# A change to a kernel

A Trainium2 kernel in raw Bass. Each change is traced through the code before it is run; then its result is given, and at the end why.

## The inputs

From the reference program:

~~~python
kernel_name = 'mk_conv_attn_hybrid_d2_conv_nchw512_r2_9337fd'
~~~

The reference program's inputs, by name, type and shape:

~~~text
x: float32 [4, 256, 32, 32]
L0_conv_gn_weight: float32 [256]
L0_conv_gn_bias: float32 [256]
L0_conv_qkv_w: float32 [768, 256]
L0_conv_qkv_b: float32 [768]
L0_conv_out_w: float32 [256, 256]
L0_conv_out_b: float32 [256]
L1_attn_qW1: float32 [256, 256]
L1_attn_qW2: float32 [256, 256]
L1_attn_kW1: float32 [256, 256]
L1_attn_kW2: float32 [256, 256]
L1_attn_vW1: float32 [256, 256]
L1_attn_vW2: float32 [256, 256]
L1_attn_aWq: float32 [256, 256]
L1_attn_aWk: float32 [256, 256]
L1_attn_aWv: float32 [256, 256]
L1_attn_Wout: float32 [256, 256]
L1_ffn_gate_w: float32 [256, 8]
L1_ffn_w1: float32 [8, 256, 1024]
L1_ffn_b1: float32 [8, 1024]
L1_ffn_w2: float32 [8, 1024, 256]
L1_ffn_b2: float32 [8, 256]
L1_ffn_ln_g: float32 [256]
L1_ffn_ln_b: float32 [256]
~~~

## The kernel

This version passes the check below. Parts that the changes do not touch are left out, as marked.

~~~python
from contextlib import ExitStack
import concourse.bass as bass
from concourse import mybir
P = 128
ALU = mybir.AluOpType
ACT = mybir.ActivationFunctionType
AXX = mybir.AxisListType.X
F32 = mybir.dt.float32
F32R = mybir.dt.float32r
I32 = mybir.dt.int32
PASSES = ((0, 0), (0, 1), (1, 0))
Q1, K1, V1, AQ, AK, SQ, VO, VA, QA, KA, VB = range(11)
DIRECT = 5
def at(turn, per_turn, n):
    return turn * per_turn + n
def hybrid_block_kernel(nc, x, q_w, k_w, v_w, oT, q_b, v_b, out_b, gn, W1, W2T, a_qk, a_vT, Wout,
                        gate_w, w1, b1, w2, b2, ln_g, ln_b, out):
    B, C, T = x.shape
    KC = C // P
    NT = T // P
    HALF = 512
    NH = T // HALF
    TOK = B * T
    TILES = TOK // P
    E = gate_w.shape[1]
    FF = w1.shape[2]
    FC = FF // P
    GROUP = C // 32
    STEP = 256
    SUB = STEP // P
    STEPS = TOK * 2 // STEP + E
    COLS = STEPS * SUB
# ... lines 33 to 37 left out
    acc_d = nc.dram_tensor("acc_rows", (TOK, C), F32, kind="Internal").ap()
    xf_d = nc.dram_tensor("xf_rows", (TOK, C), F32, kind="Internal").ap()
# ... lines 40 to 43 left out
    ctx = ExitStack()
    with ctx:
        def psum(name, cols):
            return ctx.enter_context(nc.psum_tensor(name, [P, cols], F32))
        def sem(name):
            return ctx.enter_context(nc.semaphore(name))
        def sb(name, shape, dt=F32, scope=ctx):
            return scope.enter_context(nc.sbuf_tensor(name, shape, dt))
        ps = psum("ps", 8 * 512)
        def bank(n, cols=512, count=1):
            return ps[:, n * 512:(n - 1 + count) * 512 + cols]
        ident = sb("ident", [P, P])
        ones = sb("ones", [P, P])
        same_group = sb("same_group", [P, P])
# ... lines 58 to 63 stand in the diff
        wh = bs("wh", [P, VB + 1, KC, C], F32R)
        wl = bs("wl", [P, VB + 1, KC, C], F32R)
# ... lines 66 to 69 left out
        g_row = bs("g_row", [P, C])
        b_row = bs("b_row", [P, C])
        gate_sb = bs("gate_sb", [P, KC, E])
        xn = bs("xn", [P, KC, T])
        xs = [bs(f"xs{i}", [P, KC, T], F32R) for i in range(2)]
        qs = [bs(f"qs{i}", [P, KC, T], F32R) for i in range(2)]
        ks = [bs(f"ks{i}", [P, KC, T], F32R) for i in range(2)]
        tok = bs("tok", [P, NT, C])
        prob = bs("prob", [P, 2, T])
        pr = [bs(f"pr{i}", [P, 2, T], F32R) for i in range(2)]
# ... lines 80 to 97 left out
        tl_eps = bs("tl_eps", [P, 2, NT])
        tl_r = bs("tl_r", [P, 2, NT])
        tl_mr = bs("tl_mr", [P, 2, NT])
        tl_nb = bs("tl_nb", [P, 2, NT])
        xf = bs("xf", [P, NT, C])
        xfT = bs("xfT", [P, KC, T])
        spare = bs("spare", [P, 1])
        here = ExitStack()
        raw = sb("raw", [P, 14, KC * C], F32, here)
        raw_vo = sb("raw_vo", [P, KC * C], F32, here)
        vb_wide = sb("vb_wide", [P, KC, P], F32, here)
        vb_col = sb("vb_col", [P, KC], F32, here)
        here.close()
        us = [[sb(f"us{n}{i}", [P, KC, T], F32R, here) for i in range(2)] for n in range(2)]
        here.close()
        x2 = sb("x2", [P, NT, C], F32, here)
        r_out = sb("r_out", [P, NT, C], F32, here)
        between = sb("between", [P, NT, C], F32, here)
        tn = sb("tn", [P, NT, C], F32, here)
        here.close()
        hold_r1 = sb("hold_r1", [P, 8192], F32, batch_scope)
        vs = [sb(f"vs{i}", [P, NT, C], F32R, here) for i in range(2)]
        here.close()
        v32 = sb("v32", [P, NT, C], F32, here)
        vk = [sb(f"vk{i}", [P, 2, C], F32R, here) for i in range(2)]
        here.close()
        hold_r2 = sb("hold_r2", [P, 4096], F32, batch_scope)
        batch_scope.close()
        route_scope = ExitStack()
        def rs(name, shape, dt=F32):
            return sb(name, shape, dt, route_scope)
        expert_of = ctx.enter_context(nc.sbuf_tensor("expert_of", [P, STEPS], I32))
        fresh = ctx.enter_context(nc.sbuf_tensor("fresh", [P, STEPS], I32))
        gather_at = sb("gather_at", [P, COLS], I32)
        scatter_at = sb("scatter_at", [P, COLS], I32)
        slot_w = sb("slot_w", [P, COLS])
# ... lines 134 to 149 stand in the diff
        cnt_i = rs("cnt_i", [P, E], I32)
        cnt_s = rs("cnt_s", [P, E], I32)
        need = rs("need", [P, E])
        ends_t = [rs(f"ends{i}", [P, E]) for i in range(2)]
# ... lines 154 to 169 stand in the diff
        at_m = rs("at_m", [P, COLS])
        route_scope.close()
        ex_scope = ExitStack()
        def es(name, shape, dt=F32):
            return sb(name, shape, dt, ex_scope)
# ... lines 175 to 186 left out
        now_g = es("now_g", [P, 2, SUB], I32)
        now_s = es("now_s", [P, 2, SUB], I32)
        ex_scope.close()
        rows = sb("rows", [P, 2, 4, C], F32, ex_scope)
        cols_out = sb("cols_out", [P, 2, KC, HALF], F32, ex_scope)
        ex_scope.close()
        S = {}
        def signal(name):
            S[name] = sem(name)
            return S[name]
# ... lines 197 to 227 left out
        tn_tok = signal("tn_tok")
# ... lines 229 to 233 left out
        r_dve = signal("r_dve")
# ... lines 235 to 243 left out
        tl_out = signal("tl_out")
        tl_own = signal("tl_own")
        x2_done = signal("x2_done")
        xf_norm = signal("xf_norm")
        r_ready = signal("r_ready")
        xf_ready = signal("xf_ready")
# ... lines 250 to 255 left out
        own = signal("own")
# ... lines 257 to 259 left out
        pool_end = signal("pool_end")
        sp_end = signal("sp_end")
# ... lines 262 to 268 stand in the diff
        own_r = signal("own_r")
        w1_in = [signal(f"w1_in{n}") for n in range(2)]
# ... lines 271 to 290 left out
        r_in = [signal(f"r_in{n}") for n in range(2)]
        o_mm = signal("o_mm")
# ... lines 293 to 313 stand in the diff
        HI_AT = (3, 4, 6, 7, 8, 9)
        block = ctx.enter_context(nc.Block())
# ... lines 316 to 322 left out
        def _(sp):
# ... lines 324 to 334 left out
            with nc.allow_non_contiguous_dma(reason="rows read by every partition"):
                sp.dma_start(o_row[:, :], out_b.to_broadcast((P, C))).then_inc(wa_in, 16)
# ... lines 337 to 339 left out
            with nc.allow_non_contiguous_dma(reason="rows read by every partition"):
                sp.dma_start(g_row[:, :], ln_g.to_broadcast((P, C))).then_inc(wb_in, 16)
                sp.dma_start(b_row[:, :], ln_b.to_broadcast((P, C))).then_inc(wb_in, 16)
# ... lines 343 to 354 left out
            def rows_of(b):
# ... lines 356 to 358 left out
                sp.wait_ge(xf_ready, at(b, 2, 2))
                sp.sem_inc(sp_held, 1)
                sp.dma_start(xf_t[:, bass.ds(b * NT, NT), :], xf[:, :, :]).then_inc(xf_out, 16)
# ... lines 362 to 367 left out
            sp.wait_ge(tok_out, B * 16)
            sp.wait_ge(xf_out, B * 16)
# ... lines 370 to 372 left out
            def expert_load(s, n, u, first):
# ... lines 374 to 403 left out
                sp.dma_start(b2t[:, n, :], b2[bass.ds(e, 1), :].to_broadcast((P, C))).then_inc(b_in[n], 16)
# ... lines 405 to 427 left out
        def _(pool):
# ... lines 429 to 441 left out
            wide = same_group[:, :].rearrange("p (g c) -> p g c", c=GROUP)
            make(g.affine_select(out=wide, in_=wide, compare_op=ALU.is_ge, fill=0.0,
                                 base=0, pattern=[[-GROUP, P // GROUP], [0, GROUP]], channel_multiplier=1))
            pool.wait_ge(c_made, made[0])
            make(g.affine_select(out=wide, in_=wide, compare_op=ALU.is_ge, fill=0.0, base=GROUP - 1,
                                 pattern=[[GROUP, P // GROUP], [0, GROUP]], channel_multiplier=-1))
            assert made[0] == CONSTANTS
# ... lines 449 to 452 left out
                rsqrt(gn_r[:, :], gn_var[:, :]).then_inc(gn_pow_out, 1)
            def first_norm(b, i):
# ... lines 455 to 461 stand in the diff
                    ins.then_inc(tl_own, 1)
                    pool.wait_ge(tl_own, at(b, TL_OWN, n[0]))
                def scale(which, h):
                    c = slice(4 * h, 4 * h + 4)
                    pool.wait_ge(tl_in, at(b, 4, 2 * which + h + 1))
                    own_step(rsqrt(tl_r[:, which, c], tl_eps[:, which, c]))
                    own_step(g.tensor_tensor(tl_mr[:, which, c], tl_mv[:, which, c, 0], tl_r[:, which, c], ALU.mult))
                    g.tensor_tensor(tl_nb[:, which, c], tl_mr[:, which, c], minus_one[:, 0:4],
                                    ALU.mult).then_inc(tl_out, 1)
                def stream(h):
                    c = slice(4 * h, 4 * h + 4)
                    pool.wait_ge(x2_done, at(b, 2, h + 1))
                    g.tensor_tensor(r_out[:, c, :], tok[:, c, :], x2[:, c, :], ALU.add).then_inc(r_ready, 1)
                def affine(h):
                    c = slice(4 * h, 4 * h + 4)
                    pool.wait_ge(xf_norm, at(b, 2, h + 1))
                    own_step(g.tensor_tensor(xf[:, c, :], xf[:, c, :],
                                             g_row[:, :].unsqueeze(1).to_broadcast((P, 4, C)), ALU.mult))
                    g.tensor_tensor(xf[:, c, :], xf[:, c, :],
                                    b_row[:, :].unsqueeze(1).to_broadcast((P, 4, C)), ALU.add).then_inc(xf_ready, 1)
                scale(0, 0)
# ... lines 483 to 500 stand in the diff
            group_norm(0)
            image(0, True, False)
# ... lines 503 to 510 stand in the diff
            g.iota(number_i[:, :], pattern=[[P, TILES]], base=1, channel_multiplier=1).then_inc(num_done, 1)
            g.affine_select(out=before[:, :], in_=ones[:, :], compare_op=ALU.is_gt, fill=0.0,
                            base=0, pattern=[[1, P]], channel_multiplier=-1).then_inc(num_done, 1)
# ... lines 514 to 519 stand in the diff
                    pool.wait_ge(xt_mm, at(s, 1, -1))
                    pool.sem_inc(pool_held, 1)
# ... lines 522 to 528 left out
            def scatter(s, n, first):
# ... lines 530 to 535 left out
                for h in range(SUB):
                    g.indirect_dma_start(out=acc_d, out_offset=bass.IndirectOffsetOnAxis(
                        ap=now_s[:, n, h:h + 1], axis=0), in_=y_w[:, n, h, :], in_offset=None,
                        bounds_check=TOK - 1, oob_is_err=False, compute_op=ALU.add).then_inc(added, 16)
# ... lines 540 to 548 left out
            def split_w2(s, n, u):
# ... lines 550 to 552 left out
                for f in range(4, 8):
                    pool.wait_ge(ws_act, at(s, 8, f + 1))
                    c = slice((2 * (f - 4)) * C, (2 * (f - 4) + 2) * C)
                    g.tensor_tensor(w2s[n][1][:, :, :].rearrange("p f c -> p (f c)")[:, c], w2r[:, n, c],
                                    w2s[n][0][:, :, :].rearrange("p f c -> p (f c)")[:, c].bitcast(F32),
                                    ALU.subtract).then_inc(ws_pool, 1)
# ... lines 559 to 576 left out
        def _(act):
# ... lines 578 to 587 left out
            def norm_hi(b, k):
                act.wait_ge(xn_done, at(b, KC, k + 1))
                a.copy(xs[0][:, k, :], xn[:, k, :]).then_inc(xn_hi, 1)
            def tail_norm(b, which, h):
                src, dst, ready = ((tok, x2, x2_done), (x2, xf, xf_norm))[which]
                act.wait_ge(tl_out, at(b, 4, 2 * which + h + 1))
                for j in range(4 * h, 4 * h + 4):
                    ins = a.activation(dst[:, j, :], src[:, j, :], ACT.Identity,
                                       bias=tl_nb[:, which, j:j + 1], scale=tl_r[:, which, j:j + 1])
                ins.then_inc(ready, 1)
# ... lines 598 to 601 left out
            def image(b, first, last):
# ... lines 603 to 614 left out
                def exp1(i):
# ... lines 616 to 618 left out
                    a.activation(prob[:, i % 2, :], bank(2 * (i % 2), count=2), ACT.Exp,
# ... lines 620 to 628 left out
                           bank(2 * h, count=2).rearrange("p (k t) -> p k t", k=KC)).then_inc(tn_hi, 1)
                if first:
# ... lines 631 to 638 stand in the diff
                if first:
# ... lines 640 to 656 stand in the diff
                for gi, (kind, o, n, m) in enumerate(R):
                    w(r_mm, RG, gi + 1)
                    src = bank(R_BANKS[gi % 4])
                    if kind == "u":
                        if n_u >= 2:
                            prior = [j for j in range(gi) if R[j][0] == "u"][-2]
# ... lines 663 to 665 left out
                    elif kind == "p":
# ... lines 667 to 669 left out
                    if gi == TN_AT - 1:
                        hi_tn(1)
                    if not first and gi in (GATE_AT, GATE_AT + 1):
                        gate_columns(b - 1, gi - GATE_AT)
                def exp2(i):
# ... lines 675 to 677 left out
                    a.activation(prob[:, i % 2, :], bank(2 * (i % 2), count=2), ACT.Exp,
# ... lines 679 to 683 left out
                    a.copy(pr[0][:, i % 2, :], prob[:, i % 2, :]).then_inc(p2_hi, 1)
# ... lines 685 to 692 stand in the diff
                norm_hi(0, k)
            image(0, True, False)
            with act.Fori(1, B - 1) as b:
                image(b, False, False)
            image(B - 1, False, True)
            act.wait_ge(xf_out, (B - 1) * 16)
            for which in range(2):
                for h in range(2):
                    tail_norm(B - 1, which, h)
            for h in range(2):
                gate_columns(B - 1, h)
# ... lines 704 to 710 stand in the diff
                if f < 4:
# ... lines 712 to 724 left out
                c = slice((f % 4) * 512, (f % 4 + 1) * 512)
# ... lines 726 to 783 left out
        def route(dve, v):
            done = [0]
            def step(ins):
                done[0] += 1
# ... lines 788 to 821 stand in the diff
            step(v.tensor_copy(prefix[0][:, 1:TILES, :], tile_n[:, 0:TILES - 1, :]))
            src, d = 0, 1
            while d < TILES:
                settle()
                step(v.tensor_copy(prefix[1 - src][:, 0:d, :], prefix[src][:, 0:d, :]))
                step(v.tensor_tensor(prefix[1 - src][:, d:, :], prefix[src][:, d:, :],
                                     prefix[src][:, :TILES - d, :], ALU.add))
                src, d = 1 - src, 2 * d
            settle()
            step(v.tensor_tensor(cnt_f[:, :], prefix[src][:, TILES - 1, :], tile_n[:, TILES - 1, :], ALU.add))
            settle()
            step(v.tensor_scalar(cnt_i[:, :], cnt_f[:, :], float(STEP - 1), None, ALU.add))
            settle()
            shift = STEP.bit_length() - 1
            step(v.tensor_single_scalar(cnt_s[:, :], cnt_i[:, :], shift, ALU.logical_shift_right))
# ... lines 837 to 841 left out
            while d < E:
                settle()
                step(v.tensor_copy(ends_t[1 - es_][:, 0:d], ends_t[es_][:, 0:d]))
                step(v.tensor_tensor(ends_t[1 - es_][:, d:], ends_t[es_][:, d:], ends_t[es_][:, :E - d], ALU.add))
                es_, d = 1 - es_, 2 * d
            settle()
            step(v.tensor_tensor(base[:, :], ends_t[es_][:, :], need[:, :], ALU.subtract))
            settle()
            step(v.tensor_scalar(base[:, :], base[:, :], float(STEP), None, ALU.mult))
            step(v.tensor_tensor(past[:, :, :], iota[:, 0:STEPS].unsqueeze(2).to_broadcast((P, STEPS, E)),
                                 ends_t[es_][:, :].unsqueeze(1).to_broadcast((P, STEPS, E)), ALU.is_ge))
            settle()
            step(v.tensor_reduce(expert_f[:, :], past[:, :, :], AXX, ALU.add))
            settle()
            v.tensor_scalar(expert_of[:, :], expert_f[:, :], float(E - 1), None, ALU.min).then_inc(tables, 1)
# ... lines 857 to 859 left out
            rank = bank(0, TILES * E).rearrange("p (t e) -> p t e", e=E)
            step(v.tensor_tensor(slot_all[:, :, :], rank, prefix[src][:, :, :], ALU.add))
# ... lines 862 to 890 stand in the diff
            settle()
            step(v.tensor_scalar(gather_at[:, :], at_f[:, :], 0.0, None, ALU.max))
            step(v.tensor_scalar(at_m[:, :], at_f[:, :], 0.0, float(SKIP), ALU.is_lt, ALU.mult))
            settle()
            v.tensor_tensor(scatter_at[:, :], at_f[:, :], at_m[:, :], ALU.add).then_inc(tables, 1)
        @block.vector
        def _(dve):
# ... lines 898 to 900 left out
            def step(ins):
                count[0] += 1
                ins.then_inc(own, 1)
            def settle():
                dve.wait_ge(own, before_turn[0] + count[0])
# ... lines 906 to 910 left out
            def first_block_weights():
                dve.wait_ge(c_made, CONSTANTS)
                dve.wait_ge(wa_in, A_IN)
                for k in range(KC):
                    v.tensor_scalar(vb_wide[:, k, :], ones[:, :], vb_col[:, k:k + 1], None,
                                    ALU.mult).then_inc(vb_ready, 1)
            def folded_lo(n):
                dve.wait_ge(w_hi, HI_AT[n])
                v.tensor_tensor(flat_l[:, FOLDS[n], :], bank(FOLD_BANK[n]), flat_h[:, FOLDS[n], :].bitcast(F32),
                                ALU.subtract).then_inc(w_lo, 1)
            def group_stats(b, at_bank, part):
# ... lines 922 to 932 left out
                elif part == 1:
# ... lines 934 to 939 left out
                    v.tensor_tensor(gn_d2[:, :], gn_d[:, :], gn_d[:, :], ALU.mult).then_inc(gn_stat, 1)
                elif part == 2:
                    w(gn_mm, 2, 2)
                    v.scalar_tensor_tensor(gn_var[:, :], bank(at_bank)[:, 8:8 + KC], GN_EPS, gn_avg[:, :, 1],
                                           ALU.add, ALU.add).then_inc(gn_pow_in, 1)
# ... lines 945 to 952 left out
            def group_apply(b, k):
                v.tensor_scalar(xn[:, k, :], xn[:, k, :], gn_s[:, k:k + 1], gn_t[:, k:k + 1],
                                ALU.mult, ALU.add).then_inc(xn_done, 1)
            def group_lo(b, k):
                dve.wait_ge(xn_hi, at(b, KC, k + 1))
                v.tensor_tensor(xs[1][:, k, :], xn[:, k, :], xs[0][:, k, :].bitcast(F32),
                                ALU.subtract).then_inc(xn_lo, 1)
# ... lines 960 to 965 left out
            def tail_stats(b, which, h):
                if which:
                    dve.wait_ge(x2_done, at(b, 2, h + 1))
                else:
                    dve.wait_ge(added2, at(b, 1, 1))
                src = (tok, x2)[which]
                c = range(4 * h, 4 * h + 4)
                for i in c:
                    step(v.bn_stats(tl_bn[:, which, i, :], src[:, i, :]))
                settle_aggr()
                for i in c:
                    step(v.bn_aggr(tl_mv[:, which, i, :], tl_bn[:, which, i, :]))
                settle()
                v.tensor_scalar(tl_eps[:, which, 4 * h:4 * h + 4], tl_mv[:, which, 4 * h:4 * h + 4, 1], LN_EPS,
                                None, ALU.add).then_inc(tl_in, 1)
# ... lines 981 to 984 left out
            def image(b, first, last):
                def w(s, per, n):
                    dve.wait_ge(s, at(b, per, n))
                def project_lo(gi):
                    w(pj_hi, PJ, gi + 1)
                    if gi < 4:
                        n, m = gi // 2, gi % 2
                        c = slice(n * HALF, (n + 1) * HALF)
                        v.scalar_tensor_tensor(qs[1][:, m, c], bank(gi), s_bias[:, m:m + 1],
                                               qs[0][:, m, c].bitcast(F32),
                                               ALU.add, ALU.subtract).then_inc(pj_lo, 1)
                    else:
                        j = gi - 4
                        v.tensor_tensor(vs[1][:, 2 * j:2 * j + 2, :].rearrange("p j c -> p (j c)"),
                                        bank(gi),
                                        vs[0][:, 2 * j:2 * j + 2, :].rearrange("p j c -> p (j c)").bitcast(F32),
                                        ALU.subtract).then_inc(pj_lo, 1)
# ... lines 1002 to 1005 left out
                def lo1(i):
                    w(pt_hi, NT, i + 1)
                    v.tensor_tensor(pr[1][:, i % 2, :], bank(4, count=2), pr[0][:, i % 2, :].bitcast(F32),
                                    ALU.subtract).then_inc(pt_lo, 1)
                    step(v.reciprocal(row_inv[:, i:i + 1], row_sum[:, i:i + 1]))
                def out1(i):
# ... lines 1012 to 1016 left out
                    v.scalar_tensor_tensor(tok[:, i, :], bank(6 + i % 2)[:, 0:C], row_inv[:, i:i + 1],
                                           tok[:, i, :], ALU.mult, ALU.add).then_inc(t_done, 1)
# ... lines 1019 to 1023 left out
                    v.tensor_scalar(ln_eps[:, i:i + 1], ln_mv[:, i, 1:2], LN_EPS, None,
                                    ALU.add).then_inc(ln_in, 1)
                def norm1(i):
                    w(ln_out, NT, i + 1)
                    v.tensor_scalar(tn[:, i, :], tok[:, i, :], ln_mv[:, i, 0:1], ln_r[:, i:i + 1],
                                    ALU.subtract, ALU.mult).then_inc(tn_tok, 1)
                def lo_tn(h):
                    w(tn_hi, 2, h + 1)
                    c = slice(h * HALF, (h + 1) * HALF)
                    v.tensor_tensor(xs[1][:, :, c], bank(2 * h, count=2).rearrange("p (k t) -> p k t", k=KC),
                                    xs[0][:, :, c].bitcast(F32), ALU.subtract).then_inc(tn_lo, 1)
                project_lo(0)
                project_lo(1)
                if not first:
                    tail_add(b - 1)
# ... lines 1039 to 1053 stand in the diff
                                    flat_h[:, 0:DIRECT, :].bitcast(F32), ALU.subtract).then_inc(w_lo, 1)
                    for n in range(2, len(FOLDS)):
                        folded_lo(n)
                for i in range(NT):
                    lo1(i)
                    if i + 2 < NT:
                        max1(i + 2)
                    if i >= 1:
# ... lines 1062 to 1069 stand in the diff
                out1(NT - 1)
                norm1(NT - 1)
                if not first:
                    w(xf_ready, 2, 0)
                    w(tok_out, 16, 0)
                n_u = 0
                for gi, (kind, o, n, m) in enumerate(R):
                    if kind != "v":
                        w(r_act, RG, gi + 1)
                    c = slice(n * HALF, (n + 1) * HALF)
                    if kind == "u":
# ... lines 1081 to 1083 left out
                        v.tensor_tensor(dst[1][:, m, c], prob[:, n_u % 2, 0:HALF], dst[0][:, m, c].bitcast(F32),
                                        ALU.subtract).then_inc(r_dve, 1)
                        n_u += 1
                    elif kind == "p":
                        v.tensor_tensor((qs, ks)[o][1][:, m, c], bank(R_BANKS[gi % 4]),
                                        (qs, ks)[o][0][:, m, c].bitcast(F32), ALU.subtract).then_inc(r_dve, 1)
# ... lines 1090 to 1101 left out
                def lo2(i):
                    w(p2_hi, NT, i + 1)
                    v.tensor_tensor(pr[1][:, i % 2, :], prob[:, i % 2, :], pr[0][:, i % 2, :].bitcast(F32),
                                    ALU.subtract).then_inc(p2_lo, 1)
                def values2(i):
# ... lines 1107 to 1111 left out
                    step(v.tensor_scalar(vk[0][:, i % 2, :], v32[:, i, :], row_inv[:, i:i + 1], None, ALU.mult))
                    settle()
                    v.scalar_tensor_tensor(vk[1][:, i % 2, :], v32[:, i, :], row_inv[:, i:i + 1],
                                           vk[0][:, i % 2, :].bitcast(F32), ALU.mult,
                                           ALU.subtract).then_inc(v2_done, 1)
# ... lines 1117 to 1119 left out
                for i in range(NT):
                    values2(i)
                    lo2(i)
                    if i + 2 < NT:
                        max2(i + 2)
# ... lines 1125 to 1132 stand in the diff
            group_stats(0, 3, 2)
            group_stats(0, 3, 3)
# ... lines 1135 to 1141 left out
            v.tensor_tensor(o_row[:, :], bank(7, C), o_row[:, :], ALU.add).then_inc(w_lo, 1)
            for k in range(KC):
                group_lo(0, k)
# ... lines 1145 to 1147 left out
            with dve.Fori(1, B - 1) as b:
                before_turn[0] = at(b - 1, OWN_IMAGE, start)
                image(b, False, False)
# ... lines 1151 to 1161 stand in the diff
            route(dve, v)
            def w_piece(s, n, u, f):
# ... lines 1164 to 1169 left out
                c = slice(f * 512, (f + 1) * 512)
                v.tensor_tensor(w1s[n][1][:, :, :].rearrange("p k f -> p (k f)")[:, c], w1r[:, n, c],
                                w1s[n][0][:, :, :].rearrange("p k f -> p (k f)")[:, c].bitcast(F32),
                                ALU.subtract).then_inc(ws_dve, 1)
            def x_lo(s, n):
                dve.wait_ge(xt_hi, at(s, 1, 1))
                v.tensor_tensor(xt[n][1][:, :, :].rearrange("p k t -> p (k t)"), bank(6),
                                xt[n][0][:, :, :].rearrange("p k t -> p (k t)").bitcast(F32),
                                ALU.subtract).then_inc(xt_lo, 1)
# ... lines 1179 to 1202 left out
            def chunks(i, n, first, last, split):
                if True:
                    s = i * 2 + n
                    for f in range(FC):
# ... lines 1207 to 1212 left out
                        v.tensor_tensor(hs[1][:, f, :], h32[:, gi % 4, :], hs[0][:, f, :].bitcast(F32),
                                        ALU.subtract).then_inc(h_lo, 1)
# ... lines 1215 to 1233 left out
        def _(pe):
            t = nc.tensor
            def three(out, left, right, first=True, last=True, **more):
                for n, (l, r) in enumerate(PASSES):
                    ins = t.matmul(out, left[l], right[r], start=first and n == 0, stop=last and n == 2, **more)
# ... lines 1239 to 1249 left out
            def group_average(b, at_bank, part):
# ... lines 1251 to 1254 left out
                             start=True, stop=True).then_inc(gn_mm, 1)
                else:
# ... lines 1257 to 1264 stand in the diff
                                              xf[:, 4 * h + j, k * P:(k + 1) * P], ident[:, :])
                    ins.then_inc(xf_mm, 1)
            def gate(b):
                for j in range(NT):
                    if j % 4 == 0:
                        pe.wait_ge(xf_col, at(b, 2, j // 4 + 1))
                    for k in range(KC):
                        ins = t.matmul(bank(0)[:, j * E:(j + 1) * E], xfT[:, k, j * P:(j + 1) * P],
# ... lines 1273 to 1288 left out
            def image(b, first, last):
# ... lines 1290 to 1316 left out
                def turn_tn(h):
                    w(tn_tok, NT, 4 * h + 4)
                    for k in range(KC):
                        for j in range(4):
                            ins = t.transpose(bank(2 * h + k)[:, j * P:(j + 1) * P],
                                              tn[:, 4 * h + j, k * P:(k + 1) * P], ident[:, :])
                    ins.then_inc(tn_mm, 1)
# ... lines 1324 to 1347 left out
                    pe.wait_ge(w_lo, 7)
                for i in range(NT):
# ... lines 1350 to 1363 stand in the diff
                        turn_tn(1)
                    if not first and gi == GATE_AT:
                        gate_turn(b - 1)
                    if not first and gi == GATE_AT + 3:
                        gate(b - 1)
                    if not last and gi in PE_GN:
                        if not first:
                            pe.wait_ge(xf_col, at(b - 1, 2, 2))
                        group_average(b + 1, GN_BANK, PE_GN[gi])
                    if gi == 0:
                        w(tn_lo, 2, 1)
                    if gi == 2:
# ... lines 1376 to 1382 stand in the diff
                        if R[gi - 4][0] == "p":
                            w(r_dve, RD, R_DVE[gi - 4])
                    if kind != "u" and R[gi - 1][:2] != R[gi][:2]:
                        w(r_dve, RD, R_DVE[max(j for j in range(gi) if R[j][:2] == ("u", o))])
# ... lines 1387 to 1391 left out
                    if kind == "u":
# ... lines 1393 to 1395 left out
                    elif kind == "p":
# ... lines 1397 to 1454 left out
            with pe.Fori(1, B - 1) as b:
                image(b, False, False)
            image(B - 1, False, True)
            pe.wait_ge(p2_exp, B * NT)
            gate_turn(B - 1)
            gate(B - 1)
            pe.wait_ge(g_mm, B)
            pe.sem_inc(pe_end, 1)
            pe.wait_ge(top_done, 3)
            pe.wait_ge(num_done, 3)
            flat = either[:, :, :].rearrange("p t e -> p (t e)")
# ... lines 1466 to 1474 stand in the diff
                pe.wait_ge(g_in[n], at(u, SUB * 16, SUB * 16))
                if not (isinstance(s, int) and s == 0):
# ... lines 1477 to 1542 left out
def kernel(**inputs):
# ... lines 1544 to 1548 left out
    B, C, H, W = x.shape
# ... lines 1550 to 1552 left out
    E, F = a["L1_ffn_b1"].shape
# ... lines 1554 to 1578 left out
~~~

## The check

Each version is built for the chip and then run in the instruction-level simulator with its race detector on. The run must end, and the outputs must be finite and agree with the reference within bounds. A version can fail by a data race, a semaphore race, a deadlock, NaN or inf, wrong values, a read of memory that it has not written, or a refusal by the build. The simulator fills memory that was never written with NaN and refuses most reads of bytes that still belong to an earlier tile. The race detector takes semaphore waits and drains, with what follows from them, as order. Queue order serves between TensorE's matmuls and transposes, except in the row-tile case below; on another engine it does not order a compute instruction's write after an earlier compute instruction's read, whatever the distance. It also counts as data races, when nothing orders them, two engines on one PSUM bank and 32-partition quadrant, reads included; two matmuls from different row tiles of one tiling mode into one bank and quadrant; and two Pool instructions in which different Q7 cores both read or both write the same 16 partitions, the cores being counted from each operand's start partition. A wait on an engine's compute instruction covers its earlier compute instructions. Most reads of SBUF or PSUM bytes last written under another tensor's name are refused, padding included.

## Change 1, to the kernel above

~~~diff
--- before.py
+++ after.py
@@ -58,6 +58,8 @@
         minus_half = sb("minus_half", [P, 8])
         minus_one = sb("minus_one", [P, 8])
         logits = sb("logits", [P, TILES, E])
+        top8 = sb("top8", [P, TILES, 8])
+        top_i = sb("top_i", [P, TILES, 8], mybir.dt.uint32)
         batch_scope = ExitStack()
         def bs(name, shape, dt=F32):
             return sb(name, shape, dt, batch_scope)
@@ -134,16 +136,14 @@
         before = rs("before", [P, P])
         iota_i = rs("iota_i", [P, P], I32)
         iota = rs("iota", [P, P])
-        top8 = rs("top8", [P, TILES, 8])
-        top_i = rs("top_i", [P, TILES, 8], mybir.dt.uint32)
-        top_f = rs("top_f", [P, TILES, 8])
+        top_f = rs("top_f", [P, 2, TILES])
         exps = rs("exps", [P, TILES, E])
         zsum = rs("zsum", [P, TILES])
         zinv = rs("zinv", [P, TILES])
-        is_top = [rs(f"is_top{k}", [P, TILES, E]) for k in range(2)]
+        is_top = rs("is_top", [P, 2, TILES, E])
         either = rs("either", [P, TILES, E])
-        scratch = rs("scratch", [P, TILES, E])
-        top_w = [rs(f"top_w{k}", [P, TILES]) for k in range(2)]
+        scratch = rs("scratch", [P, 2, TILES, E])
+        top_w = rs("top_w", [P, 2, TILES])
         prefix = [rs(f"prefix{i}", [P, TILES, E]) for i in range(2)]
         slot_all = rs("slot_all", [P, TILES, E])
         cnt_f = rs("cnt_f", [P, E])
@@ -154,16 +154,18 @@
         base = rs("base", [P, E])
         past = rs("past", [P, STEPS, E])
         expert_f = rs("expert_f", [P, STEPS])
-        slot_f = [rs(f"slot_f{k}", [P, TILES]) for k in range(2)]
-        slot_i = [rs(f"slot_i{k}", [P, TILES], I32) for k in range(2)]
-        lo_i = [rs(f"lo_i{k}", [P, TILES], I32) for k in range(2)]
-        hi_i = [rs(f"hi_i{k}", [P, TILES], I32) for k in range(2)]
-        lo_f = [rs(f"lo_f{k}", [P, TILES]) for k in range(2)]
-        hi_f = [rs(f"hi_f{k}", [P, TILES]) for k in range(2)]
+        slot_f = rs("slot_f", [P, 2, TILES])
+        slot_i = rs("slot_i", [P, 2, TILES], I32)
+        lo_i = rs("lo_i", [P, 2, TILES], I32)
+        hi_i = rs("hi_i", [P, 2, TILES], I32)
+        lo_f = rs("lo_f", [P, 2, TILES])
+        hi_f = rs("hi_f", [P, 2, TILES])
         number_i = rs("number_i", [P, TILES], I32)
         number = rs("number", [P, TILES])
-        pick_lo = rs("pick_lo", [P, 4, P])
-        pick_hi = rs("pick_hi", [P, 4, 2, COLS])
+        PICK = 8
+        pick_lo = rs("pick_lo", [P, 2 * TILES, P])
+        pick_hi = rs("pick_hi", [P, 2 * TILES, 2, COLS])
+        one_hot = rs("one_hot", [P, 2 * TILES, COLS])
         at_f = rs("at_f", [P, COLS])
         at_g = rs("at_g", [P, COLS])
         at_s = rs("at_s", [P, COLS])
@@ -262,7 +264,9 @@
         top_done = signal("top_done")
         exp_done = signal("exp_done")
         rank_mm = signal("rank_mm")
-        pick_done = signal("pick_done")
+        one_hots = signal("one_hots")
+        pick_w = signal("pick_w")
+        pick_n = signal("pick_n")
         pick_mm = signal("pick_mm")
         num_done = signal("num_done")
         tables = signal("tables")
@@ -293,21 +297,24 @@
         o_act = signal("o_act")
         o_dve = signal("o_dve")
         o_out = [signal(f"o_out{n}") for n in range(2)]
-        R = [("u", 0, 0, 0), ("u", 0, 0, 1), ("u", 1, 0, 0), ("u", 1, 0, 1),
-             ("u", 0, 1, 0), ("u", 0, 1, 1), ("u", 1, 1, 0), ("u", 1, 1, 1)]
-        R += [("p", 0, n, m) for n in range(NH) for m in range(KC)]
-        R += [("u", 2, n, m) for n in range(NH) for m in range(KC)]
-        R += [("p", 1, n, m) for n in range(NH) for m in range(KC)]
+        def parts(kind, operand, half):
+            return [(kind, operand, half, m) for m in range(KC)]
+        R = (parts("u", 0, 0) + parts("u", 1, 0) + parts("p", 0, 0) + parts("p", 1, 0)
+             + parts("u", 0, 1) + parts("u", 1, 1) + parts("u", 2, 0) + parts("p", 0, 1)
+             + parts("u", 2, 1) + parts("p", 1, 1))
         R += [("v", 2, j, 0) for j in range(NT // 2)]
         RG = len(R)
         R_DVE = [sum(k != "v" for k, *_ in R[:g + 1]) for g in range(RG)]
         RD = R_DVE[-1]
         R_BANKS = (4, 5, 6, 7)
-        TN_AT = 3
-        GATE_AT = 8
-        PE_GN = {12: 0, 16: 1}
-        DVE_GN = {8: 0, 14: 1, 18: 2, 19: 3}
+        TN_AT = 5
+        H1_AT = 8
+        GATE_AT = 10
+        PE_GN = {14: 0, 18: 1}
+        DVE_GN = {10: 0, 15: 1, 18: 2, 19: 3}
         GN_BANK = 1
+        ACT_TAIL = {0: (0, 1), 3: (1, 0), 4: (1, 1)}
+        DVE_TAIL = {2: (1, 0), 3: (1, 1)}
         FOLDS = (SQ, VO, VA, QA, KA, VB)
         FOLD_BANK = (4, 5, 4, 5, 6, 7)
         FOLD_AT = (1, 2, 5, 6, 7, 8)
@@ -455,7 +462,7 @@
                 pool.wait_ge(ln_in, at(b, NT, i + 1))
                 rsqrt(ln_r[:, i:i + 1], ln_eps[:, i:i + 1]).then_inc(ln_out, 1)
             TL_OWN = 8 + 2
-            def last_norms(b, between_norms):
+            def last_norms(b, between_norms, affines=True):
                 n = [0]
                 def own_step(ins):
                     n[0] += 1
@@ -483,18 +490,20 @@
                 stream(0)
                 scale(0, 1)
                 stream(1)
+                between_norms(0)
+                between_norms(1)
                 scale(1, 0)
-                between_norms(0)
+                between_norms(2)
                 scale(1, 1)
-                between_norms(1)
-                affine(0)
-                between_norms(2)
-                affine(1)
-                assert n[0] == TL_OWN
+                if affines:
+                    affine(0)
+                    between_norms(3)
+                    affine(1)
+                assert n[0] == TL_OWN or not affines
             def image(b, first, last):
                 if not first:
                     last_norms(b - 1, lambda i: first_norm(b, i))
-                for i in range(0 if first else 3, NT):
+                for i in range(0 if first else 4, NT):
                     first_norm(b, i)
                 if not last:
                     group_norm(b + 1)
@@ -503,8 +512,8 @@
             with pool.Fori(1, B - 1) as b:
                 image(b, False, False)
             image(B - 1, False, True)
-            last_norms(B - 1, lambda i: None)
-            pool.wait_ge(xf_ready, 2 * B)
+            last_norms(B - 1, lambda i: None, affines=False)
+            pool.wait_ge(tl_out, 4 * B)
             pool.sem_inc(pool_end, 1)
             ends(pool, 1, (pe_end, act_end, dve_end, sp_end))
             g.iota(iota_i[:, :], pattern=[[1, P]], base=0, channel_multiplier=0).then_inc(num_done, 1)
@@ -514,6 +523,12 @@
             pool.wait_ge(num_done, 3)
             g.tensor_copy(iota[:, :], iota_i[:, :]).then_inc(num_done, 1)
             g.tensor_copy(number[:, :], number_i[:, :]).then_inc(num_done, 1)
+            for c in range(2 * TILES // PICK):
+                first = c * PICK % TILES
+                pool.wait_ge(one_hots, c + 1)
+                g.tensor_tensor(pick_hi[:, c * PICK:(c + 1) * PICK, 0, :], one_hot[:, c * PICK:(c + 1) * PICK, :],
+                                number[:, first:first + PICK].unsqueeze(2).to_broadcast((P, PICK, COLS)),
+                                ALU.mult).then_inc(pick_n, 1)
             pool.wait_ge(tables, 4)
             def gather(s, n, first):
                 if not first:
@@ -631,8 +646,6 @@
                     act.wait_ge(w_lo, 3)
                 for gi in range(6):
                     project_hi(gi)
-                if not first:
-                    tail_norm(b - 1, 0, 0)
                 exp1(0)
                 for gi in range(6, PJ):
                     project_hi(gi)
@@ -640,17 +653,17 @@
                     act.wait_ge(wb_in, B_IN)
                     a.copy(flat_h[:, 0:DIRECT, :], raw[:, 4:4 + DIRECT, :]).then_inc(w_hi, 1)
                 else:
-                    tail_norm(b - 1, 0, 1)
+                    tail_norm(b - 1, 0, 0)
                 exp1(1)
                 if first:
                     for n in range(2, len(FOLDS)):
                         folded_hi(n)
                 for i in range(NT):
                     hi1(i)
+                    if not first and i in ACT_TAIL:
+                        tail_norm(b - 1, *ACT_TAIL[i])
                     if i + 2 < NT:
                         exp1(i + 2)
-                    if not first and i < 2:
-                        tail_norm(b - 1, 1, i)
                     if i == 6:
                         hi_tn(0)
                 n_u = 0
@@ -685,8 +698,8 @@
                 for i in range(NT):
                     exp2(i)
                     hi2(i)
-                    if not last and i in (3, 4):
-                        norm_hi(b + 1, i - 3)
+                    if not last and i in (2, 3):
+                        norm_hi(b + 1, i - 2)
             folded_hi(0)
             folded_hi(1)
             for k in range(KC):
@@ -704,7 +717,7 @@
             act.wait_ge(xf_col, 2 * B)
             act.sem_inc(act_end, 1)
             act.wait_ge(top_done, 2)
-            a.activation(exps[:, :, :], scratch[:, :, :], ACT.Exp).then_inc(exp_done, 1)
+            a.activation(exps[:, :, :], scratch[:, 0, :, :], ACT.Exp).then_inc(exp_done, 1)
             act.wait_ge(tables, 4)
             def w_piece(s, n, u, f):
                 first = isinstance(s, int) and s < 2
@@ -788,34 +801,30 @@
                 ins.then_inc(own_r, 1)
             def settle():
                 dve.wait_ge(own_r, done[0])
+            def pair(a):
+                return a[:, :, :].rearrange("p k t -> p (k t)")
             def wide(a):
                 return a.unsqueeze(2).to_broadcast((P, TILES, E))
-            for t in range(TILES):
-                step(v.max(top8[:, t, :], logits[:, t, :]))
-            settle()
-            v.tensor_tensor(scratch[:, :, :], logits[:, :, :], wide(top8[:, :, 0]), ALU.subtract).then_inc(top_done, 1)
-            for t in range(TILES):
-                step(v.max_index(top_i[:, t, :], top8[:, t, :], logits[:, t, :]))
-            settle()
-            v.tensor_copy(top_f[:, :, :], top_i[:, :, :]).then_inc(top_done, 1)
+            v.tensor_tensor(scratch[:, 0, :, :], logits[:, :, :], wide(top8[:, :, 0]),
+                            ALU.subtract).then_inc(top_done, 1)
+            v.tensor_copy(top_f[:, :, :], top_i[:, :, 0:2].rearrange("p t k -> p k t")).then_inc(top_done, 1)
             dve.wait_ge(top_done, 2)
             dve.wait_ge(num_done, 5)
-            experts = iota[:, 0:E].unsqueeze(1).to_broadcast((P, TILES, E))
-            for k in range(2):
-                step(v.tensor_tensor(is_top[k][:, :, :], wide(top_f[:, :, k]), experts, ALU.is_equal))
-            settle()
-            v.tensor_tensor(either[:, :, :], is_top[0][:, :, :], is_top[1][:, :, :], ALU.add).then_inc(top_done, 1)
+            step(v.tensor_tensor(is_top[:, :, :, :].rearrange("p k t e -> p (k t) e"),
+                                 pair(top_f).unsqueeze(2).to_broadcast((P, 2 * TILES, E)),
+                                 iota[:, 0:E].unsqueeze(1).to_broadcast((P, 2 * TILES, E)), ALU.is_equal))
+            settle()
+            v.tensor_tensor(either[:, :, :], is_top[:, 0, :, :], is_top[:, 1, :, :], ALU.add).then_inc(top_done, 1)
             dve.wait_ge(exp_done, 1)
             step(v.tensor_reduce(zsum[:, :], exps[:, :, :], AXX, ALU.add))
+            for k in range(2):
+                step(v.tensor_tensor(scratch[:, k, :, :], exps[:, :, :], is_top[:, k, :, :], ALU.mult))
             settle()
             step(v.reciprocal(zinv[:, :], zsum[:, :]))
+            step(v.tensor_reduce(pair(top_w), scratch[:, :, :, :].rearrange("p k t e -> p (k t) e"), AXX, ALU.add))
+            settle()
             for k in range(2):
-                settle()
-                step(v.tensor_tensor(scratch[:, :, :], exps[:, :, :], is_top[k][:, :, :], ALU.mult))
-                settle()
-                step(v.tensor_reduce(top_w[k][:, :], scratch[:, :, :], AXX, ALU.add))
-                settle()
-                step(v.tensor_tensor(top_w[k][:, :], top_w[k][:, :], zinv[:, :], ALU.mult))
+                step(v.tensor_tensor(top_w[:, k, :], top_w[:, k, :], zinv[:, :], ALU.mult))
             dve.wait_ge(rank_mm, 1)
             tile_n = bank(1, TILES * E).rearrange("p (t e) -> p t e", e=E)
             step(v.memset(prefix[0][:, 0:1, :], 0.0))
@@ -862,29 +871,32 @@
             settle()
             step(v.tensor_tensor(slot_all[:, :, :], slot_all[:, :, :],
                                  base[:, :].unsqueeze(1).to_broadcast((P, TILES, E)), ALU.add))
+            settle()
             for k in range(2):
-                settle()
-                step(v.tensor_tensor(scratch[:, :, :], slot_all[:, :, :], is_top[k][:, :, :], ALU.mult))
-                settle()
-                step(v.tensor_reduce(slot_f[k][:, :], scratch[:, :, :], AXX, ALU.add))
-                settle()
-                step(v.tensor_copy(slot_i[k][:, :], slot_f[k][:, :]))
-                settle()
-                step(v.tensor_single_scalar(lo_i[k][:, :], slot_i[k][:, :], P - 1, ALU.bitwise_and))
-                step(v.tensor_single_scalar(hi_i[k][:, :], slot_i[k][:, :], 7, ALU.logical_shift_right))
-                settle()
-                step(v.tensor_copy(lo_f[k][:, :], lo_i[k][:, :]))
-                step(v.tensor_copy(hi_f[k][:, :], hi_i[k][:, :]))
-            settle()
-            for j in range(2 * TILES):
-                t, k = j // 2, j % 2
-                if j >= 4:
-                    dve.wait_ge(pick_mm, j - 3)
-                v.tensor_scalar(pick_lo[:, j % 4, :], iota[:, :], lo_f[k][:, t:t + 1], None, ALU.is_equal)
-                v.tensor_scalar(pick_hi[:, j % 4, 0, :], iota[:, 0:COLS], hi_f[k][:, t:t + 1],
-                                number[:, t:t + 1], ALU.is_equal, ALU.mult)
-                v.tensor_scalar(pick_hi[:, j % 4, 1, :], iota[:, 0:COLS], hi_f[k][:, t:t + 1],
-                                top_w[k][:, t:t + 1], ALU.is_equal, ALU.mult).then_inc(pick_done, 1)
+                step(v.tensor_tensor(scratch[:, k, :, :], slot_all[:, :, :], is_top[:, k, :, :], ALU.mult))
+            settle()
+            step(v.tensor_reduce(pair(slot_f), scratch[:, :, :, :].rearrange("p k t e -> p (k t) e"), AXX, ALU.add))
+            settle()
+            step(v.tensor_copy(pair(slot_i), pair(slot_f)))
+            settle()
+            step(v.tensor_single_scalar(pair(lo_i), pair(slot_i), P - 1, ALU.bitwise_and))
+            step(v.tensor_single_scalar(pair(hi_i), pair(slot_i), 7, ALU.logical_shift_right))
+            settle()
+            step(v.tensor_copy(pair(lo_f), pair(lo_i)))
+            step(v.tensor_copy(pair(hi_f), pair(hi_i)))
+            settle()
+            for c in range(2 * TILES // PICK):
+                k, t = c * PICK // TILES, slice(c * PICK % TILES, c * PICK % TILES + PICK)
+                j = slice(c * PICK, (c + 1) * PICK)
+                v.tensor_tensor(one_hot[:, j, :], iota[:, 0:COLS].unsqueeze(1).to_broadcast((P, PICK, COLS)),
+                                hi_f[:, k, t].unsqueeze(2).to_broadcast((P, PICK, COLS)),
+                                ALU.is_equal).then_inc(one_hots, 1)
+                v.tensor_tensor(pick_lo[:, j, :], iota[:, :].unsqueeze(1).to_broadcast((P, PICK, P)),
+                                lo_f[:, k, t].unsqueeze(2).to_broadcast((P, PICK, P)), ALU.is_equal)
+                dve.wait_ge(one_hots, c + 1)
+                v.tensor_tensor(pick_hi[:, j, 1, :], one_hot[:, j, :],
+                                top_w[:, k, t].unsqueeze(2).to_broadcast((P, PICK, COLS)),
+                                ALU.mult).then_inc(pick_w, 1)
             dve.wait_ge(pick_mm, 2 * TILES)
             v.tensor_copy(slot_w[:, :], bank(2)[:, COLS:2 * COLS]).then_inc(tables, 1)
             step(v.tensor_scalar(at_f[:, :], bank(2)[:, 0:COLS], -1.0, None, ALU.add))
@@ -1039,15 +1051,15 @@
                 project_lo(2)
                 project_lo(3)
                 project_lo(4)
-                if not first:
-                    tail_stats(b - 1, 0, 0)
                 project_lo(5)
                 max1(0)
                 if not first:
-                    tail_stats(b - 1, 0, 1)
+                    tail_stats(b - 1, 0, 0)
                 project_lo(6)
                 project_lo(7)
                 max1(1)
+                if not first:
+                    tail_stats(b - 1, 0, 1)
                 if first:
                     dve.wait_ge(w_hi, 5)
                     v.tensor_tensor(flat_l[:, 0:DIRECT, :], raw[:, 4:4 + DIRECT, :],
@@ -1062,8 +1074,8 @@
                         out1(i - 1)
                     if i >= 2:
                         norm1(i - 2)
-                    if not first and i < 2:
-                        tail_stats(b - 1, 1, i)
+                    if not first and i in DVE_TAIL:
+                        tail_stats(b - 1, *DVE_TAIL[i])
                     if i == 6:
                         lo_tn(0)
                 norm1(NT - 2)
@@ -1125,8 +1137,8 @@
                     if not last:
                         if i in (1, 2):
                             group_apply(b + 1, i - 1)
-                        if i in (4, 5):
-                            group_lo(b + 1, i - 4)
+                        if i in (3, 4):
+                            group_lo(b + 1, i - 3)
             group_stats(0, 3, 0)
             first_block_weights()
             group_stats(0, 3, 1)
@@ -1151,11 +1163,32 @@
                 assert count[0] == OWN_IMAGE, count[0]
             before_turn[0], count[0] = start + (B - 2) * OWN_IMAGE, 0
             image(B - 1, False, True)
+            settle()
+            def tops(tiles):
+                for t in tiles:
+                    step(v.max(top8[:, t, :], logits[:, t, :]))
+                settle()
+                for t in tiles:
+                    step(v.max_index(top_i[:, t, :], top8[:, t, :], logits[:, t, :]))
             tail_add(B - 1)
-            for which in range(2):
-                for h in range(2):
-                    tail_stats(B - 1, which, h)
+            tail_stats(B - 1, 0, 0)
+            tail_stats(B - 1, 0, 1)
+            tail_stats(B - 1, 1, 0)
+            tops(range(0, NT))
+            tail_stats(B - 1, 1, 1)
+            tops(range(NT, 2 * NT))
+            for h in range(2):
+                c = slice(4 * h, 4 * h + 4)
+                dve.wait_ge(xf_norm, 2 * (B - 1) + h + 1)
+                step(v.tensor_tensor(xf[:, c, :], xf[:, c, :],
+                                     g_row[:, :].unsqueeze(1).to_broadcast((P, 4, C)), ALU.mult))
+                settle()
+                v.tensor_tensor(xf[:, c, :], xf[:, c, :],
+                                b_row[:, :].unsqueeze(1).to_broadcast((P, 4, C)), ALU.add).then_inc(xf_ready, 1)
+            tops(range(2 * NT, 3 * NT))
             gate_read(B - 1)
+            settle()
+            tops(range(3 * NT, 4 * NT))
             settle()
             dve.sem_inc(dve_end, 1)
             ends(dve, 1, (pe_end, act_end, sp_end, pool_end))
@@ -1257,8 +1290,8 @@
                     t.matmul(bank(at_bank)[:, 8:8 + KC], same_group[:, :], gn_d2[:, :],
                              start=True, stop=True).then_inc(gn_mm, 1)
             def gate_turn(b):
-                pe.wait_ge(xf_ready, at(b, 2, 2))
                 for h in range(2):
+                    pe.wait_ge(xf_ready, at(b, 2, h + 1))
                     for k in range(KC):
                         for j in range(4):
                             ins = t.transpose(bank(2 * h + k)[:, j * P:(j + 1) * P],
@@ -1350,14 +1383,14 @@
                     turn1(i)
                     if i + 2 < NT:
                         scores(i + 2, qs, xs, s_mm)
-                    if i == NT - 2:
-                        turn_tn(0)
                     if i == 1:
                         w(pj_lo, PJ, PJ)
                         if first:
                             pe.wait_ge(w_lo, 9)
                     if i >= 1:
                         mix1(i - 1)
+                    if i == NT - 2:
+                        turn_tn(0)
                 mix1(NT - 1)
                 for gi, (kind, o, n, m) in enumerate(R):
                     if gi == TN_AT:
@@ -1376,7 +1409,7 @@
                         w(t_done, NT, 7)
                     if gi == 3:
                         w(t_done, NT, 8)
-                    if gi == 4:
+                    if gi == H1_AT:
                         w(tn_lo, 2, 2)
                     if gi >= 4:
                         w(r_act, RG, gi - 3)
@@ -1466,9 +1499,11 @@
             t.matmul(bank(0, TILES * E), before[:, :], flat, start=True, stop=True)
             t.matmul(bank(1, TILES * E), ones[:, :], flat, start=True, stop=True).then_inc(rank_mm, 1)
             for j in range(2 * TILES):
-                pe.wait_ge(pick_done, j + 1)
-                t.matmul(bank(2, 2 * COLS), pick_lo[:, j % 4, :],
-                         pick_hi[:, j % 4, :, :].rearrange("p a c -> p (a c)"),
+                if j % PICK == 0:
+                    pe.wait_ge(pick_w, j // PICK + 1)
+                    pe.wait_ge(pick_n, j // PICK + 1)
+                t.matmul(bank(2, 2 * COLS), pick_lo[:, j, :],
+                         pick_hi[:, j, :, :].rearrange("p a c -> p (a c)"),
                          start=(j == 0), stop=(j == 2 * TILES - 1)).then_inc(pick_mm, 1)
             pe.wait_ge(tables, 4)
             def x_turn(s, n, u):
~~~

### Trace

1. The diff in order.
- `top8`, `top_i` move to the outer scope. `top_f` and `scratch` change shape, and `is_top`, `top_w` and the slot tables merge their two `k` copies. `pick_lo`/`pick_hi` grow from 4 entries to 64, and `one_hot` is new.
- Semaphore `pick_done` becomes `one_hots`, `pick_w`, `pick_n`.
- `R` is reordered; `TN_AT` goes 3 to 5, `H1_AT`=8 is new, `GATE_AT` goes 8 to 10, the GN tables move, and `ACT_TAIL`/`DVE_TAIL` are new.
- Pool: `between_norms` calls move, and the last image drops its affines. Pool also multiplies `one_hot` by `number`.
- ACT and DVE: tail calls and `norm_hi`/`group_lo` move. DVE takes the last affine on `xf` and the `tops` work.
- `route` is batched. PE: `gate_turn` waits per half, `turn_tn(0)` follows `mix1`, the half-1 wait moves to gi 8, and pick matmuls wait in groups of 8.

2. Sizes. `bank(2 * h, count=2)` viewed as `(k t)` with 512-column halves gives KC=2, so C=256. `4 * h` with h<2 gives NT=8, T=1024. `tops(range(3 * NT, 4 * NT))` gives B=4, TILES=32. `top8` and `top_i` add 1024 bytes each outside the batch scope; the full total cannot be formed from the printed lines.

3. Selection tables. Is `top_i` written before `top_f` reads it? `tops` covers tiles 0-7, 8-15, 16-23, 24-31, each with `settle()` between `max` and `max_index`, and a `settle()` precedes `dve_end`. Every written entry has landed. The view `"p t k -> p k t"` of 32x2 matches `top_f` [P,2,32].

4. Pick. Chunks c=0..7 with PICK=8: c=0 is k=0, t=0..7; c=4 is k=1, t=0..7. Pool's `first = c * PICK % TILES` agrees. Could Pool read `number` before its own copy lands? `one_hots` is raised by DVE after `dve.wait_ge(num_done, 5)`, which covers that copy. DVE writes plane 1 of `pick_hi` and Pool plane 0, so bytes are disjoint. PE waits both counts, and `pick_lo` precedes the `pick_w` instruction on DVE. This closes.

5. Last-image affine. Could `xf_ready` be met by mixed increments from Pool and DVE? DVE's `w(xf_ready, 2, 0)` in image B-1 already waits for Pool's 6. DVE then waits `xf_norm` 7 and 8, settles between multiply and add, and raises 7 and 8. Pool ends on `tl_out` 4*B=16, which its last scale raises. No mixing remains.

6. Deadlock in the moved tail. DVE i=1 gives `ln_in` 1, i=2 gives `ln_in` 2 and then `tl_in` 3 through `(1, 0)`. Pool runs norms 0 and 1, then `scale(1, 0)`. ACT takes `(1, 0)` at i=3 after `hi1(3)`, so DVE's `lo1(3)` is not held up. DVE i=3 gives `ln_in` 3 and `tl_in` 4; Pool then gives `tl_out` 4 for ACT at i=4. The chain advances.

7. `R` by number: gi 0,1 = u0 half 0; 2,3 = u1 half 0; 4,5 = p0 half 0; 6,7 = p1 half 0; 8,9 = u0 half 1; 10,11 = u1 half 1; 12,13 = u2 half 0; 14,15 = p0 half 1; 16,17 = u2 half 1; 18,19 = p1 half 1; 20-23 = v. Could u2 destroy operand 0 too early? Half 0 is overwritten from gi 12, after p0 half 0 at 4,5; half 1 from 16, after 14,15. The `max(j ...)` waits give u index 1 at gi 4, 3 at gi 6, 9 at gi 14. Producer order holds.

8. Shared bytes. After `here.close()`, `us00, us01, us10, us11` (2*1024*4 = 8192 bytes each) occupy the places later given to `x2, r_out, between, tn` (8*256*4 = 8192 each). So `us[1][1]` is `tn`. The DVE line is `v.tensor_tensor(dst[1][:, m, c], prob[...], dst[0]...)`. The `dst` choice is left out, but u0 and u1 are both live until the projections, so they need the two sets. Were u0 on `us[1]`, the earlier passing order would overwrite `tn` at gi 1, before its turn at gi 3; so u1 is on `us[1]`.

9. Which `tn` rows does u1 half 0 hit? gi 2 (m=0) covers bytes 0-2047, tiles 0 and 1, read by `turn_tn(0)` before the R loop. gi 3 (m=1) covers bytes 4096-6143, tiles 4 and 5. `turn_tn(1)` reads `tn[:, 4 * h + j, ...]` with h=1, tiles 4-7.

10. Is gi 3's write after that read? Formerly `TN_AT` was 3: PE issued `turn_tn(1)` before matmul 3, so `r_mm` 4 covered it, and ACT's `hi_tn(1)` came at gi 2, before its gi 3 work. Now PE issues matmuls 3 and 4 first and `turn_tn(1)` only at gi 5. ACT runs `hi_tn(1)` after its gi 4 work. DVE's gi 3 subtraction waits only `w(r_act, RG, gi + 1)`, count 4, which follows `r_mm` 4, before the transposes.

11. Could PE's side order it the other way? At gi 4 PE waits `r_act` 1 and `r_dve` for u0, count 2; at gi 5, `r_act` 2. Neither covers DVE's write at count 4, nor would such an order be right, since tiles 4 and 5 would then be lost. The Trainium skill's overview says engines run in parallel and synchronize only through semaphores, and that unsynchronized access to one memory is a hazard. The left-out DVE lines 1081-1083 sit beside the destination choice; no printed wait there covers `tn_mm` 2.

12. Weighing. Steps 3-7 close. In steps 9-11 PE reads `tn` tiles 4-5 while DVE may write the same bytes as `us11` gi 3, with no wait either way, in every image. The unordered pair itself holds on every schedule. The forecast is a data race in the first image's R phase.

Verdict before the run: it fails with a data race (chance of passing: 7 in 100).

### Result

The version failed with a data race.

~~~text
RaceCondition: Single-core race (core 0)
WRITE(us11) without proper synchronization with prior op READ(tn) which is PE instruction #517, but this WRITE is only synchronized with PE instructions through #504.
Prior Instruction I-5438 :  PE Matmult wait:S[tn_tok]>=8 out=[dt.float32@ps_set+1024:[[4096, 128], [1, 128]]] in=[dt.float32@ident_set:[[128, 128], [1, 128]], dt.float32@tn_set+1024:[[2048, 128], [1, 128]]] start_tensor_calc=True stop_tensor_calc=True is_transpose=True tile_size=(128, 128) tile_position=(0, 0) 
Current Instruction I-2601 : DVE TensorTensor wait:S[own]>=45 out=[dt.float32r@us11_set+1024:[[2048, 128], [1, 512]]] in=[dt.float32@prob_set+1024:[[2048, 128], [1, 512]], dt.float32@us10_set+1024:[[2048, 128], [1, 512]]] op=AluOpType.subtract  update:S[r_dve]++1
~~~

## Trying a fix

Step 10 found it: `us11_set+1024`, 512 elements, is the subtraction at `gi` 3; `tn_set+1024` is tile 4 in `turn_tn(1)`, PE #517, beyond the covered #504. `TN_AT = 5` set it off; one cure is to put the turn ahead of matmul 3, whose count the write already carries.

~~~diff
--- before.py
+++ after.py
@@ -308,5 +308,5 @@
         RD = R_DVE[-1]
         R_BANKS = (4, 5, 6, 7)
-        TN_AT = 5
+        TN_AT = 3
         H1_AT = 8
         GATE_AT = 10
~~~

With `TN_AT` at 3, `turn_tn(1)` precedes matmul 3, so `r_mm` 4 and then `r_act` 4 order the write after the read. ACT's `hi_tn(1)` after `gi` 2 needs only transposes that PE issues before it waits on `r_act`, so no cycle appears. `H1_AT`, the new `R` and the gate positions stay. The risk is a second fault in the moved tail, the gate or the batched routing, or in left-out lines tied to `TN_AT`. Chance of passing: 84 in 100.

The patched version passed the check.

The pass confirms that `TN_AT = 3` removes the reported pair and that the rest of the change survives the check; the patched version was not run on a chip. It cures the fault with an order already carried by the wait. It gives up one part of the change: `turn_tn(1)` and `hi_tn(1)` are no longer two groups later in `R`. The printed code shows no second place to mend.

## Why change 1 failed

The rule is the check's own: a write and a read of the same bytes on two engines need an order that semaphore waits or drains give. Before the change, `TN_AT = 3` put the turn ahead of matmul 3, so the count that released the DVE write also covered the read. A chip would be exposed too: the Trainium skill's overview calls unsynchronized access to one memory a real hazard. A DVE write landing first would turn u1 values into `xs`.

The trace in hindsight. Steps 8 to 11 reached the cause, and step 10 decided it. One word of that step is false: it says that the subtraction "waits only" on `r_act`, while the message shows a wait for `own` 45 too. That is DVE's own count and adds no order after the late transposes, so the conclusion stands.

Step 8 inferred that u1 writes `us11`, because the `dst` lines are left out; the message settles it. Step 11 leaned on unseen waits there, also settled for this pair.

To carry over. When a reorder moves a read later in an engine's sequence, list the tensors that share its bytes and check that each later write to those bytes still stands behind a wait that covers the read.
